# A change to a kernel

A Trainium2 kernel in raw Bass. Each change is traced through the code before it is run; then its result is given, and at the end why.

## The inputs

From the reference program:

~~~python
kernel_name = 'mk_decoder_postln_d1_seqx_r4_bd1d26'
~~~

The reference program's inputs, by name, type and shape:

~~~text
x: float32 [16, 256, 256]
ctx_1024: float32 [16, 256, 256]
L0_attn_wq: float32 [256, 256]
L0_attn_bq: float32 [256]
L0_attn_wk: float32 [256, 256]
L0_attn_bk: float32 [256]
L0_attn_wv: float32 [256, 256]
L0_attn_bv: float32 [256]
L0_attn_wo: float32 [256, 256]
L0_attn_bo: float32 [256]
L0_attn_w1: float32 [16, 256]
L0_attn_b1: float32 [256]
L0_attn_w2: float32 [256, 16]
L0_attn_b2: float32 [16]
L0_attn_hadamard: float32 [8, 8]
L0_attn_rot: float32 [16, 8, 3]
L0_xattn_wq1: float32 [16, 16, 16]
L0_xattn_wk1: float32 [16, 16, 16]
L0_xattn_wq2: float32 [16, 16, 16]
L0_xattn_wk2: float32 [16, 16, 16]
L0_xattn_wv: float32 [16, 16, 16]
L0_xattn_wo: float32 [256, 256]
L0_xattn_gain: float32 []
L0_ffn_router_w: float32 [256, 4]
L0_ffn_router_b: float32 [4]
L0_ffn_load_balancer: float32 [4]
L0_ffn_sw_w1: float32 [256, 1024]
L0_ffn_sw_w3: float32 [256, 1024]
L0_ffn_sw_w2: float32 [1024, 256]
L0_ffn_me_eq_w: float32 [256, 256]
L0_ffn_me_eq_b: float32 [256]
L0_ffn_me_wv: float32 [256, 256]
L0_ffn_me_bv: float32 [256]
L0_ffn_me_wo: float32 [256, 256]
L0_ffn_me_bo: float32 [256]
L0_ffn_me_c1w: float32 [256, 512]
L0_ffn_me_c1b: float32 [512]
L0_ffn_me_c2w: float32 [512, 256]
L0_ffn_me_c2b: float32 [256]
L0_ffn_ce_syn_w: float32 [256, 256]
L0_ffn_ce_syn_b: float32 [256]
L0_ffn_ce_wv: float32 [256, 256]
L0_ffn_ce_bv: float32 [256]
L0_ffn_ce_wo: float32 [256, 256]
L0_ffn_ce_bo: float32 [256]
L0_ffn_ce_n1g: float32 [256]
L0_ffn_ce_n1b: float32 [256]
L0_ffn_ce_f1w: float32 [256, 512]
L0_ffn_ce_f1b: float32 [512]
L0_ffn_ce_f2w: float32 [512, 256]
L0_ffn_ce_f2b: float32 [256]
L0_ffn_ce_n2g: float32 [256]
L0_ffn_ce_n2b: float32 [256]
L0_ffn_ce_gen_w: float32 [256, 256]
L0_ffn_ce_gen_b: float32 [256]
L0_ffn_ml_w1: float32 [256, 1024]
L0_ffn_ml_b1: float32 [1024]
L0_ffn_ml_w2: float32 [1024, 256]
L0_ffn_ml_b2: float32 [256]
~~~

## The kernel

This version passes the check below. Parts that the changes do not touch are left out, as marked.

~~~python
from contextlib import ExitStack
from concourse import mybir
F32 = mybir.dt.float32
F32R = mybir.dt.float32r
ALU = mybir.AluOpType
ACT = mybir.ActivationFunctionType
AX = mybir.AxisListType
NP = 8
TOK = 512
EPS = 1e-5
SPARE = 163840
TWO_PI = 6.283185307179586
# ... lines 13 to 25 left out
    def wait_ge(self, sem, count):
        if count > self.at.get(sem.name, 0):
            self.e.wait_ge(sem, count)
            self.at[sem.name] = count
# ... lines 30 to 32 left out
        self.w, self.sem = w, sem
    def done(self, ins):
        ins.then_inc(self.sem, 1)
        self.counts[self.sem.name] = self.counts.get(self.sem.name, 0) + 1
    def wait(self):
        self.w.wait_ge(self.sem, self.counts.get(self.sem.name, 0))
# ... lines 39 to 43 left out
    def wait(self):
        if self.last:
            self.w.wait_ge(*self.last[0])
    def done(self, ins, sem):
        ins.then_inc(sem, 1)
        self.counts[sem.name] = self.counts.get(sem.name, 0) + 1
        self.last[:] = [(sem, self.counts[sem.name])]
class Place:
    def __init__(self, M, at):
        self.M, self.at = M, at
# ... lines 54 to 66 left out
def f32(ap):
    return ap.bitcast(F32)
# ... lines 69 to 76 left out
class Mem:
    def __init__(self, nc, ctx, a, out):
        self.nc, self.ctx, self.a, self.out = nc, ctx, a, out
        self.PP = [ctx.enter_context(nc.psum_tensor(f"ps{i}", [128, 2, 512], F32)) for i in range(4)]
        self.P = [self.PP[i // 2][:, i % 2, :] for i in range(8)]
# ... lines 82 to 93 left out
        self.free = {}
        self.d_const = self.sem("d_const")
        self.dve_seq = self.sem("dve_seq")
        self.pool_seq = self.sem("pool_seq")
    def sem(self, name):
        return self.ctx.enter_context(self.nc.semaphore(name))
# ... lines 100 to 121 left out
def phase_a(M):
    nc, a, P, PP, X1, C, ident, nhalf = M.nc, M.a, M.P, M.PP, M.X1, M.C, M.ident, M.nhalf
    NIT = 2 * NP
    NJ = 4 * NIT
    put = Place(M, 0)
    XT = put("XT", [128, 2, TOK])
    XH = [put(f"XH{i}", [128, 2, 2, TOK], F32R) for i in range(2)]
    wqk = put("wqk", [128, 2, 2, 2, 256], F32R)
    QS0 = put("QS", [128, 2, 3, TOK], F32R)
    QS1 = Place(M, SPARE)("QS1", [128, 2, 3, TOK], F32R)
    ST = {i: put(f"ST{i}", [128, 8, TOK], F32R) for i in (1, 2, 0)}
    H1 = [put(f"H1_{i}", [128, 2, TOK]) for i in range(8)]
    EE = put("EE", [128, 4, TOK])
# ... lines 135 to 142 left out
    SQ = put("SQ", [128, TOK])
# ... lines 144 to 173 left out
    M.spare = SPARE
# ... lines 175 to 226 left out
    pool_seq = M.pool_seq
# ... lines 228 to 288 left out
    def sync(e, first, step):
        w = Passed(e)
        def load_x(p):
            w.wait_ge(dve_x, 2 * p)
            w.wait_ge(dve_xs, p)
            dma(e, XT[:, :, :], xT[:, :, p * TOK:(p + 1) * TOK], d_xt)
# ... lines 295 to 355 left out
    def tensor(e, first, step):
        w = Passed(e)
        def busy(b, n):
            for i in range(n):
                mm(e, P[b][:, :], wqk[:, 1, 0, 0, 0:128], XH[0][:, 0, 0, :], True, True)
# ... lines 361 to 474 left out
        free = M.free
# ... lines 476 to 487 left out
        free[6] = project(1, 0, 6, free0)
        free[7] = project(1, 1, 7, free1)
        busy(0, 8)
        for J in PERIODS:
# ... lines 492 to 525 left out
            for r in range(2, 4):
                if J < NJ:
                    if J == 0 and r == 3:
                        w.wait_ge(*free[6])
                        busy(6, 3)
# ... lines 531 to 604 left out
    def vector(e, first, step):
        w = Passed(e)
        seq = Chain(w, dve_seq)
        def split_x(p, k):
# ... lines 609 to 612 left out
            elif k == 1:
                w.wait_ge(dve_x, 2 * p + 1)
                e.tensor_tensor(XH[p % 2][:, :, 1, :], XT[:, :, :], f32(XH[p % 2][:, :, 0, :]), ALU.subtract).then_inc(dve_x, 1)
# ... lines 616 to 628 left out
        def project(n, c, b):
# ... lines 630 to 637 left out
            e.scalar_tensor_tensor(out=QS[:, c, 1, :], in0=P[b][:, :], scalar=bias, in1=f32(QS[:, c, 0, :]),
                                   op0=ALU.add, op1=ALU.subtract).then_inc(dve_qs, 1)
# ... lines 640 to 658 left out
        def split_w(k, landed):
# ... lines 660 to 662 left out
            e.tensor_tensor(wqk[:, k, 1, :, :], raw[:, k, :, :], f32(wqk[:, k, 0, :, :]), ALU.subtract).then_inc(dve_wqk, 1)
# ... lines 664 to 715 left out
        for J in PERIODS:
# ... lines 717 to 770 left out
            if p is not None:
# ... lines 772 to 777 left out
                e.tensor_tensor(RC[:, 0, :], RC[:, 0, :], RC[:, 1, :], ALU.subtract).then_inc(dve_tx, 1)
# ... lines 779 to 797 left out
            if norm_due(J):
                p, tiles = norm_due(J)
                w.wait_ge(pool_rs, p + 1)
                for v in tiles:
                    t = e.tensor_scalar(X1[:, 4 * p + v, :], X1[:, 4 * p + v, :], AG[:, v, 0:1], RS[:, v:v + 1], ALU.subtract, ALU.mult)
                if v == 3:
                    t.then_inc(dve_nrm, 1)
    def gpsimd(e, first, step):
        w = Passed(e)
        one = Serial(w)
        one.done(e.memset(zero[:, :], 0.0), pool_zero)
        one.done(e.memset(nhalf[:, :], -0.5), pool_seq)
# ... lines 810 to 818 left out
        for J in PERIODS:
# ... lines 820 to 823 left out
            if p is not None:
# ... lines 825 to 828 left out
                one.done(e.tensor_scalar(RS[:, :], AG[:, :, 1], EPS, None, ALU.add), pool_seq)
# ... lines 830 to 835 left out
            if J in (NJ + 3, NJ + 4):
                p = POOL_NORM
                for v in (0, 1) if J == NJ + 3 else (2, 3):
                    one.wait()
                    one.done(e.tensor_scalar(X1[:, 4 * p + v, :], X1[:, 4 * p + v, :], AG[:, v, 0:1], RS[:, v:v + 1], ALU.subtract, ALU.mult),
                             pool_nrm if v == 3 else pool_seq)
# ... lines 842 to 844 left out
LEAD = 14
SECOND_VALUES = (25, 29, 31, 33)
NU = 4 * NP
NB = 2 * NP
NS = 8 * NU
LAST_STEP = NS + 51
BUSY = {-11: 3, -10: 1, -9: 1, -8: 1, -7: 1, -6: 1, -5: 1, -4: 2, -3: 1, -2: 1}
def phase_b(M, a_end):
    nc, a, P, PP, X1, ident, nhalf = M.nc, M.a, M.P, M.PP, M.X1, M.ident, M.nhalf
    put = Place(M, 0)
    KS = put("KS", [128, 2, 3, 2, TOK], F32R)
    CH0 = put("CH0", [128, 2, 2, TOK], F32R)
    CR1 = put("CR1", [128, 2, TOK])
    bv = put("bdv", [128, 2, 128])
    put("gap_v", [128, 256])
    XF = put("XF", [128, TOK])
    XS = put("XSb", [128, 2, 3, TOK], F32R)
    wo = put("wob", [128, 2, 2, 256], F32R)
    KT0 = put("KT0", [128, 4, 2, TOK], F32R)
    PX = [put(f"PX{i}", [128, 2, 2, 256]) for i in range(3)]
    OT = [put(f"OT{i}", [128, 2, 256]) for i in range(2)]
    KT = [KT0, put("KT1", [128, 4, 2, TOK], F32R)]
    VT0 = put("VT0", [128, 4, 16, 32])
    QT1 = put("QT1", [128, 4, 2, 256], F32R)
    CH = [CH0, put("CH1", [128, 2, 2, TOK], F32R)]
    PR = put("PR", [128, 2, 16, 16])
    OC = put("OC", [128, 2, 8, 16])
    OQ = put("OQ", [128, 16, 16])
    VT = [VT0, put("VT1", [128, 4, 16, 32])]
    ones = put("ones_b", [4, 2, TOK], F32R)
    NR0 = put("NR0", [32, 256], F32R)
    OH = put("OH", [128, 2, 2, 2, 2, 128], F32R)
    ON = Place(M, 156928)("ON", [128, 2, 128])
    put = Place(M, M.spare)
    CR = [put("CR0", [128, 2, TOK]), CR1]
    put.at = M.spare + 4160
    bd = put("bd", [128, 5, 2, 128])
    wor = put("wor", [128, 2, 256])
    put.at = M.spare + 4160
    QT = [put("QT0", [128, 4, 2, 256], F32R), QT1]
    NM = [put(f"NM{i}", [128, 2, 2, 2, 4]) for i in range(2)]
    NS2 = [put(f"NS2_{i}", [128, 8, 2, 4], F32R) for i in range(2)]
    NR = [NR0, put("NR1", [32, 256], F32R)]
    ngain = put("ngain", [128, 1])
    gains = put("gains", [128, 1])
    kones = put("kones_b", [4, 2])
    ZR = put("ZR", [128, 2, 4, 2])
    VM = put("VM", [128, 16])
    VR = put("VR", [128, 16])
    G = put("G", [128, 2, 2, 2, 128], F32R)
# ... lines 895 to 901 stand in the diff
    ctxT = a["ctxT"].rearrange("(c p) t -> p c t", c=2)
    T = {}
    n = 0
    for name, wd in (("me_c1w", 512), ("me_wo", 256), ("ce_wvT", 256), ("ce_wo", 256), ("me_wv", 256),
                     ("me_eqB", 258), ("ce_synT", 256), ("router_w", 4), ("ce_gen_w", 256), ("ce_f1w", 512)):
        T[name] = FB[:, n:n + 2 * wd].rearrange("p (k n) -> p k n", k=2)
        n += 2 * wd
    R1 = FB[:, n:n + 516].rearrange("p (k n) -> p k n", k=2)
    R2 = FB[:, n + 516:n + 1028].rearrange("p (k n) -> p k n", k=2)
    RI, ROWS = FB[:, n + 1028:n + 1540].rearrange("p (k n) -> p k n", k=2), FB[:, n + 1028:n + 1540]
    n += 1540
    SR = FB[:, n:n + 64].rearrange("p (k m) -> p k m", k=2)
    vc = FB[:, n + 64:n + 192].rearrange("p (v k m) -> p v k m", v=2, k=2)
    v2 = FB[:, n + 192:n + 256].rearrange("p (k m) -> p k m", k=2)
    vb = FB[:, n + 256:n + 518]
    bv2 = vb[:, 0:4].rearrange("p (k m) -> p k m", k=2)
    bo32, n1b = [vb[:, 4 + 64 * i:68 + 64 * i].rearrange("p (k m) -> p k m", k=2) for i in range(2)]
    sums, spread, BS = vb[:, 132:134], vb[:, 134:262], T["me_eqB"].rearrange("p k n -> p (k n)")[:, 0:512]
    PRODUCTS = ((RI, T["ce_wvT"], T["ce_wo"], 256, 0), (R1, T["me_wv"], T["me_eqB"], 258, 0), (Wce, T["ce_synT"], RI, 256, 2),
                (R2, T["me_wo"], R1, 258, 4), None, (Wme, R2, T["me_c1w"], 512, 8))
    d_w = M.sem("b_w")
    d_ones = M.sem("b_ones")
    d_cr = M.sem("b_cr")
    d_ld = [[M.sem(f"b_ld{i}_{h}") for h in range(4)] for i in range(2)]
    d_mr = [M.sem(f"b_mr{i}") for i in range(2)]
    d_T = M.sem("b_T")
    d_V = M.sem("b_V")
    pe_g = M.sem("b_pe_g")
    pe_k = M.sem("b_pe_k")
    pe_x = M.sem("b_pe_x")
    pe_v = M.sem("b_pe_v")
    pe_max = M.sem("b_pe_max")
    pe_rows = M.sem("b_pe_rows")
    pe_st = M.sem("b_pe_st")
    pe_pv = M.sem("b_pe_pv")
    pe_o = M.sem("b_pe_o")
    pe_n = M.sem("b_pe_n")
    pe_out = M.sem("b_pe_out")
    pe_fold = M.sem("b_pe_fold")
    act_g = M.sem("b_act_g")
    act_k = M.sem("b_act_k")
    act_x = M.sem("b_act_x")
    act_vt = M.sem("b_act_vt")
    act_nr = M.sem("b_act_nr")
    act_ex = M.sem("b_act_ex")
    act_ot = M.sem("b_act_ot")
    act_oq = M.sem("b_act_oq")
    act_oh = M.sem("b_act_oh")
# ... lines 950 to 955 stand in the diff
    dve_vr = M.sem("b_dve_vr")
    dve_oh = M.sem("b_dve_oh")
    dve_x2 = M.sem("b_dve_x2")
    dve_ag = M.sem("b_dve_ag")
    dve_fold = M.sem("b_dve_fold")
    dve_seq = M.dve_seq
    pool_vt = M.sem("b_pool_vt")
    pool_c = M.sem("b_pool_c")
    pool_ks = M.sem("b_pool_ks")
    pool_xs = M.sem("b_pool_xs")
    pool_oc = M.sem("b_pool_oc")
    pool_on = M.sem("b_pool_on")
    pool_nrm = M.sem("b_pool_nrm")
    pool_seq = M.pool_seq
    LATE = {NP - 2: 55, NP - 1: 87}
    def stats_due(s):
        for p, at in LATE.items():
            for v, k in enumerate((0, 12, 14, 16)):
                if s == at + k:
                    return 0, p, v
        for v in range(4):
            p = due(s, 57 + 2 * v, 32, NP)
            if p is not None:
                return 1, p, v
        return None
    def sums_due(s):
        for p, at in LATE.items():
            if s == at + 24:
                return 0, p
        p = due(s, 65, 32, NP)
        return None if p is None else (1, p)
    def scale_due(s):
        for p, at in LATE.items():
            for v, k in enumerate((37, 39, 53, 55)):
                if s == at + k:
                    return 0, p, v
        for v in range(4):
            p = due(s, 68 + 2 * v, 32, NP)
            if p is not None:
                return 1, p, v
# ... lines 996 to 1013 left out
    def k_due(s):
        for m in range(2):
            B = due(s, 8 * m - 37, 16, NB)
            if B is not None and B != 2:
                return B, m
            if s == 3 + 4 * m:
                return 2, m
        return None
# ... lines 1022 to 1031 left out
    def out_due(s):
        for b in range(2):
# ... lines 1034 to 1037 left out
            if s == NS + 11 + 12 * b:
                return NP - 1, b, (0, 1)
        return None
    def turn_o_due(s):
        for f in range(2):
            u = due(s, 5 + 4 * f, 8, NU)
            if u is not None:
                return u, f
        return None
    def values_due(s):
        return due(s, 2, 2, 4 * NU)
    def rows_due(s):
        return due(s, -5, 8, NU)
    def turn_n_due(s):
        return NU - 1 if s == NS + 13 else due(s, 23, 8, NU - 1)
    def ctx_due(s):
        return 2 if s == 5 else 1 if s == -36 else s // 32 + 2 if s in range(32, 32 + 32 * (NP - 3), 32) else None
    def split_due(s, k):
        return 1 if s == 2 * k - 4 else s // 32 + 2 if s in range(2 * k + 18, 2 * k + 18 + 32 * (NP - 2), 32) else None
    def fold_due(s):
        return 13 if s == NS + 2 else due(s, NS - 12, 1, 13)
    def sync(e):
        w = Passed(e)
        def load_ctx(p):
            w.wait_ge(pool_c, 4 * (p - 1))
            w.wait_ge(pe_v, 4 * (p - 1))
            if p == 1:
                after(w, "stack")
            dma(e, CR[p % 2][:, :, :], ctxT[:, :, p * TOK:(p + 1) * TOK], d_cr)
        def ones_rows(i):
            w.wait_ge(dve_w, 5)
            if i:
                after(w, "w2")
            else:
                after_stack(w, 14)
            for g in range(2):
                dma(e, f32(KT[i][64 * g + 48:64 * g + 52, :, :, :]).rearrange("r i m t -> r i (m t)"),
                    f32(ones[:, :, :]).rearrange("r m t -> r (m t)").unsqueeze(1).to_broadcast([4, 4, 1024]), d_ones)
        def load(B, i):
            p, c = B // 2, B % 2
            if B == 0:
                after_stack(w, 14)
                w.wait_ge(dve_w, 4)
                w.wait_ge(pe_g, 1)
# ... lines 1082 to 1087 stand in the diff
                h = 2 * i + g
                dma(e, f32(k[64 * g:64 * g + 48, i, :, :]).rearrange("r m t -> r (m t)"),
                    f32(KS[16 * h:16 * h + 16, c, :, :, :]).rearrange("d l m t -> d (l m t)"), d_ld[B % 2][i])
                if B:
                    w.wait_ge(pool_xs, 3 * B + 3)
                    dma(e, f32(q[64 * g:64 * g + 48, i, :, :]).rearrange("r b t -> r (b t)"), f32(XS[16 * h:16 * h + 16, c, :, :]), d_ld[B % 2][i])
        def put_maxima(u):
            q, b = QT[u // 2 % 2], u % 2
            w.wait_ge(act_nr, u + 1)
            w.wait_ge(pe_st, 8 * (u - 4) + 8)
            for g in range(2):
                dma(e, f32(q[64 * g + 48:64 * g + 52, :, b, :]), f32(NR[u % 2][16 * g:16 * g + 16, :]), d_mr[u % 2])
        def load_fold():
            for i in range(4):
                w.wait_ge(d_ld[0][i], 64 * NP)
                w.wait_ge(d_ld[1][i], 64 * NP)
            w.wait_ge(pe_v, 4 * NP)
            for name in T:
                dma(e, T[name], a[name].rearrange("(c p) n -> p c n", c=2), d_T)
            w.wait_ge(d_ones, 80)
            for o, name in ((vb, "vb"), (vc, "vc"), (v2, "v2"), (br[:, :, :], "br"), (cols[:, :], "cols")):
                dma(e, o, a[name], d_V)
            dma(e, BC[:, 0, :], a["BC"][:, 0, :], d_V)
        def first_queries():
            w.wait_ge(dve_w, 4)
            w.wait_ge(pe_g, 1)
            w.wait_ge(pool_xs, 3)
            for i in range(4):
                for g in range(2):
                    h = 2 * i + g
                    dma(e, f32(QT[0][64 * g:64 * g + 48, i, :, :]).rearrange("r b t -> r (b t)"), f32(XS[16 * h:16 * h + 16, 0, :, :]), d_ld[0][i])
        def first(i):
            if i == 0:
                load_ctx(0)
            elif i == 1:
                dma(e, bd[:, :, :, :], a["bdw"], d_w)
            else:
                dma(e, wor[:, :, :], a["xwoT"].rearrange("(c p) n -> p c n", c=2), d_w)
                dma(e, kones[:, :], a["kones"], d_ones)
        def step(s):
            if s == -33:
                first_queries()
            u = due(s, -4, 8, NU)
            if u is not None:
                put_maxima(u)
            p = ctx_due(s)
            if p is not None:
                load_ctx(p)
            for i in range(4):
                B = due(s, 3 * i - 23, 16, NB)
                if B is not None:
                    load(B, i)
            for i, at in enumerate((-16, -6)):
                if s == at:
                    ones_rows(i)
            if s == NS - 28:
                load_fold()
        return first, step
    def tensor(e):
        w = Passed(e)
        free = M.free
        low = P[6][:, 0:256]
        def busy(n, b=4):
            if not n:
                return
            if b == 6:
                w.wait_ge(*free[6])
            w.wait_ge(a_end["tanh"], 16 * 2 * NP)
            w.wait_ge(dve_g, 1)
            w.wait_ge(pool_c, 1)
            for i in range(n):
                mm(e, P[b], G[:, 0, 0, 0, :], CH0[:, 0, 0, :], True, True)
        def prep_k(B, m):
            p, c = B // 2, B % 2
            w.wait_ge(dve_g, 1)
# ... lines 1163 to 1169 stand in the diff
            if p < NP - 2:
                w.wait_ge(*a_end["nrm"](p))
            else:
                w.wait_ge(pool_nrm, scaled(True, p))
            w.wait_ge(*free[6])
            for i in range(4):
                t = e.transpose(P[6][:, 128 * i:128 * i + 128], X1[:, 4 * p + i, 128 * c:128 * c + 128], ident)
            t.then_inc(pe_x, 1)
            free[6] = (act_x, B + 1)
        def prep_v(p, i):
            w.wait_ge(dve_w, 2)
            w.wait_ge(d_cr, 16 * (p + 1))
            w.wait_ge(*free[6])
            for c in range(2):
                t = mm(e, low[:, 128 * c:128 * c + 128], CR[p % 2][:, c, 128 * i:128 * i + 128], bv[:, c, :], c == 0, True)
            t.then_inc(pe_v, 1)
            free[6] = (act_vt, 4 * p + i + 1)
        def maxima(s):
            u, i, qc = s // 8, s % 8 // 2, s % 2
            B, b = u // 2, u % 2
            k, q = KT[B % 2], QT[B % 2]
            w.wait_ge(dve_red, s - 1)
            w.wait_ge(a_end["tanh"], 16 * 2 * NP)
            w.wait_ge(d_ld[B % 2][i], 64 * (B // 2 + 1))
            for g in range(2):
                t = mm(e, PP[qc][:, g, :].rearrange("p (m n) -> p m n", m=2), q[64 * g:64 * g + 48, i, b, 128 * qc:128 * qc + 128],
                       k[64 * g:64 * g + 48, i, :, 256 * b:256 * b + 256], True, True)
            t.then_inc(pe_max, 1)
        def rows(u):
            w.wait_ge(dve_ns, 2 * u + 2)
            w.wait_ge(*free[6])
            for qc in range(2):
                t = e.transpose(low[0:32, 128 * qc:128 * qc + 128], f32(NS2[u % 2][:, 4 * qc:4 * qc + 4, :, :]).rearrange("p g l n -> p (g l n)"), ident)
            t.then_inc(pe_rows, 1)
            free[6] = (act_nr, u + 1)
        def scores(s):
            u, i, m = s // 8, s % 8 // 2, s % 2
            B, b = u // 2, u % 2
            k, q = KT[B % 2], QT[B % 2]
            w.wait_ge(d_ones, 80)
            w.wait_ge(d_mr[u % 2], 32 * (u // 2 + 1))
            w.wait_ge(act_ex, s)
            for kc in range(2):
                for g in range(2):
                    t = mm(e, P[4 + g][:, 256 * kc:256 * kc + 256], k[64 * g:64 * g + 52, i, m, 256 * b + 128 * kc:256 * b + 128 * kc + 128],
                           q[64 * g:64 * g + 52, i, b, :], kc == 0, True)
            t.then_inc(pe_st, 1)
# ... lines 1217 to 1256 left out
        def fold(f):
            b = f % 2 if f < 12 else f - 8
            if f >= 12:
                w.wait_ge(act_ex, NS)
            w.wait_ge(d_T, 160)
            w.wait_ge(d_V, 96)
            w.wait_ge(dve_red, NS)
            w.wait_ge(dve_fold, f - 1)
            if f < 12 and PRODUCTS[f // 2]:
                dst, left, right, n, there = PRODUCTS[f // 2]
                c = f % 2
                w.wait_ge(dve_fold, there)
                for k in range(2):
                    t = mm(e, P[b][:, 0:n], left[:, k, 128 * c:128 * c + 128], right[:, k, :], k == 0, k == 1)
            elif f == 8:
                w.wait_ge(dve_fold, 2)
                for v in range(4):
                    k = v % 2
                    t = mm(e, P[b][32 * v:32 * v + 32, 0:256], vc[:, v // 2, k, :], (RI, T["ce_wo"])[v // 2][:, k, :], True, True)
                for k in range(2):
                    t = mm(e, P[b][32 * k:32 * k + 32, 256:512], v2[:, k, :], T["ce_gen_w"][:, k, :], False, True)
            elif f == 9:
                w.wait_ge(dve_fold, 9)
                mm(e, P[b][:, 0:256], spread, ROWS[:, 0:256], True, True)
                t = mm(e, P[b][:, 256:512], spread[0:64, :], ROWS[0:64, 256:512], False, True)
            elif f == 12:
                for v in range(4):
                    k = v % 2
                    t = mm(e, P[b][32 * v:32 * v + 32, :], (SR, n1b)[v // 2][:, k, :], T[("me_c1w", "ce_f1w")[v // 2]][:, k, :], True, True)
            else:
                w.wait_ge(dve_fold, 13)
                for c in range(4):
                    t = mm(e, P[b][:, 2 * c:2 * c + 2], BS[:, 128 * c:128 * c + 128], sums, c == 0, True)
            t.then_inc(pe_fold, 1)
        def first():
            w.wait_ge(d_w, 32)
            w.wait_ge(*free[7])
            for m in range(2):
                for c in range(2):
                    t = mm(e, P[7][:, 128 * (2 * m + c):128 * (2 * m + c) + 128], bd[:, 2 * m + 1, c, :], bd[:, 2 * m, c, :], m == 0 and c == 0, True)
            t.then_inc(pe_g, 1)
# ... lines 1298 to 1305 stand in the diff
                busy(1, 6)
            if s == 16:
# ... lines 1308 to 1313 stand in the diff
            if v is not None:
                values(v)
            u = rows_due(s)
            if u is not None:
                rows(u)
            o = turn_o_due(s)
            if o is not None:
                turn_o(*o)
            u = turn_n_due(s)
            if u is not None:
                turn_n(u)
            k = k_due(s)
            if k is not None:
                prep_k(*k)
            B = x_due(s)
            if B is not None:
                prep_x(B)
            v = v_due(s)
            if v is not None:
                prep_v(*v)
            o = out_due(s)
            if o is not None:
                output(*o)
            f = fold_due(s)
            if f is not None:
                fold(f)
        return first, step
    def scalar(e):
        w = Passed(e)
        maps = P[7].rearrange("p (m c n) -> p m c n", m=2, c=2)
        low, low7 = P[6][:, 0:256], P[7][:, 0:256]
        def first():
            w.wait_ge(pe_g, 1)
            for c in range(2):
                t = e.activation(G[:, :, c, 0, :], maps[:, :, c, :], ACT.Copy)
            t.then_inc(act_g, 1)
        def step(s):
            if s == FIRST_STEP:
                after(w, "xs", "stack")
            v = values_due(s - 1)
            if v is not None:
                f = v % 4 // 2
                w.wait_ge(pe_pv, v + 1)
                w.wait_ge(pe_o, 2 * (v // 4 - 1) + f + 1)
                w.wait_ge(dve_gain, 1)
                e.activation(OT[f][:, v % 2, :], P[6][:, 0:256], ACT.Copy, bias=0.0, scale=gains[:, 0:1]).then_inc(act_ot, 1)
            u = rows_due(s - 1)
            if u is not None:
                w.wait_ge(pe_rows, u + 1)
                w.wait_ge(d_mr[u % 2], 32 * (u // 2))
                e.activation(NR[u % 2][:, :], low[0:32, :], ACT.Copy).then_inc(act_nr, 1)
            B = x_due(s - 1)
            if B is not None:
                w.wait_ge(pe_x, B + 1)
                w.wait_ge(pool_xs, 3 * B)
                e.activation(XF[:, :], P[6], ACT.Copy).then_inc(act_x, 1)
            v = v_due(s - 1)
            if v is not None:
                p, i = v
                w.wait_ge(pe_v, 4 * p + i + 1)
                w.wait_ge(pool_vt, 1 + min(p, 1))
                w.wait_ge(pe_pv, 16 * (p - 1))
                e.activation(VT[p % 2][:, i, :, 0:16], low.rearrange("p (h e) -> p h e", h=16), ACT.Copy).then_inc(act_vt, 1)
            u = turn_n_due(s - 1)
            if u is not None:
                p, c, b = u // 4, u // 2 % 2, u % 2
                w.wait_ge(pe_n, u + 1)
                w.wait_ge(pe_out, 4 * (p - 1) + 2 * b + 2)
                after(w, "attend")
                e.activation(OH[:, b, c, 0, :, :], low7.rearrange("p (q t) -> p q t", q=2), ACT.Copy).then_inc(act_oh, 1)
            k = k_due(s - 1)
# ... lines 1385 to 1392 stand in the diff
                w.wait_ge(pool_on, u)
                e.activation(OQ[:, :, :], OC[:, :, :, :].rearrange("p q h e -> p (q h) e"), ACT.Square, bias=0.0, scale=0.25).then_inc(act_oq, 1)
            if 0 <= s < NS:
                w.wait_ge(pe_st, s + 1)
                w.wait_ge(pe_pv, (s - 3) // 2 + 1)
                w.wait_ge(dve_w, 4)
                e.activation(PX[s % 3][:, :, :, :], PP[2][:, :, :].rearrange("p g (c q) -> p g c q", c=2), ACT.Exp, bias=0.0, scale=0.25).then_inc(act_ex, 1)
        return first, step
    def vector(e):
        w = Passed(e)
        seq = Chain(w, dve_seq)
        maps = P[7].rearrange("p (m c n) -> p m c n", m=2, c=2)
        v7 = P[7].rearrange("p (q n e) -> p q n e", q=2, e=32)
        low, low7 = P[6][:, 0:256], P[7][:, 0:256]
        def first():
            w.wait_ge(act_g, 1)
            for c in range(2):
                t = e.tensor_tensor(G[:, :, c, 1, :], maps[:, :, c, :], f32(G[:, :, c, 0, :]), ALU.subtract)
            t.then_inc(dve_g, 1)
        def signed_gains():
            w.wait_ge(M.d_const, 32)
            seq.done(e.tensor_scalar(ngain[:, :], M.gcol[:, :], -1.0, None, ALU.mult))
            seq.wait()
            e.scalar_tensor_tensor(out=gains[:, :], in0=M.const("second"), scalar=ngain[:, 0:1], in1=M.const("others"),
                                   op0=ALU.mult, op1=ALU.add).then_inc(dve_gain, 1)
        def center_values():
            after(w, "stack")
            w.wait_ge(d_w, 32)
            w4 = bd[:, 4, :, :].rearrange("p c (h e) -> p (c h) e", e=16)
            seq.done(e.tensor_reduce(VM[:, :], w4, AX.X, ALU.add))
            seq.wait()
            seq.done(e.tensor_scalar(VM[:, :], VM[:, :], 1.0 / 16, None, ALU.mult))
            seq.wait()
            e.tensor_tensor(bv[:, :, :].rearrange("p c (h e) -> p (c h) e", e=16), w4, VM[:, :].unsqueeze(2).to_broadcast([128, 16, 16]),
                            ALU.subtract).then_inc(dve_w, 2)
        def step(s):
            o = out_due(s - 1)
            if o is not None:
                p, b, halves = o
                n = len(halves)
                tile = 4 * p + 2 * b + halves[0]
                w.wait_ge(pe_out, tile + n)
                x2 = X1[:, tile:tile + n, :]
                e.tensor_tensor(x2, x2, P[6][:, 0:256 * n].rearrange("p (v f) -> p v f", v=n), ALU.add).then_inc(dve_x2, n)
            o = turn_o_due(s - 1)
            if o is not None:
                u, f = o
                w.wait_ge(pe_o, 2 * u + f + 1)
                seq.done(e.reciprocal(ZR[:, :, :, :].rearrange("p q h m -> p q (h m)"), v7[:, :, :, 16]))
                seq.wait()
                w.wait_ge(pool_oc, u)
                after(w, "combine")
                e.tensor_tensor(PR[:, :, 8 * f:8 * f + 8, :], v7[:, :, :, 0:16],
                                ZR[:, :, :, :].rearrange("p q h m -> p q (h m)").unsqueeze(3).to_broadcast([128, 2, 8, 16]), ALU.mult).then_inc(dve_pr, 1)
            t = s + LEAD
            if 0 <= t < NS:
                u, i, qc = t // 8, t % 8 // 2, t % 2
                w.wait_ge(pe_max, t + 1)
                e.tensor_reduce(NM[u % 2][:, qc, :, :, i], PP[qc][:, :, :].rearrange("p g (m k) -> p g m k", m=2),
                                AX.X, ALU.max, negate=True).then_inc(dve_red, 1)
                if t % 8 == 7:
                    ns, nm = NS2[u % 2], NM[u % 2][:, :, :, :, :].rearrange("p q g m i -> p (q g m) i")
                    w.wait_ge(dve_red, t + 1)
                    w.wait_ge(pe_rows, u - 1)
                    e.tensor_copy(ns[:, :, 0, :], nm).then_inc(dve_ns, 1)
                    w.wait_ge(dve_ns, 2 * u + 1)
                    e.tensor_tensor(ns[:, :, 1, :], nm, f32(ns[:, :, 0, :]), ALU.subtract).then_inc(dve_ns, 1)
            u = due(s, 15, 8, NU)
            if u is not None:
# ... lines 1462 to 1467 stand in the diff
                after_stack(w, 13)
                e.tensor_copy(wo[:, :, 0, :], wor[:, :, :]).then_inc(dve_w, 1)
                w.wait_ge(dve_w, 3)
                e.tensor_tensor(wo[:, :, 1, :], wor[:, :, :], f32(wo[:, :, 0, :]), ALU.subtract).then_inc(dve_w, 1)
            if s == -25:
                signed_gains()
            if s == -26:
                w.wait_ge(d_ones, 16)
                e.tensor_copy(ones[:, :, :], kones[:, :].unsqueeze(2).to_broadcast([4, 2, TOK])).then_inc(dve_w, 1)
            u = turn_n_due(s - 1)
            if u is not None:
                c, b = u // 2 % 2, u % 2
                w.wait_ge(act_oh, u + 1)
                e.tensor_tensor(OH[:, b, c, 1, :, :], low7.rearrange("p (q t) -> p q t", q=2), f32(OH[:, b, c, 0, :, :]), ALU.subtract).then_inc(dve_oh, 1)
            n = stats_due(s)
            if n is not None:
                i, p, v = n
                if i:
                    w.wait_ge(dve_x2, 4 * p + 4)
                else:
                    after(w, "attend")
                seq.done(e.bn_stats(BN[i][:, v, :], X1[:, 4 * p + v, :]))
            n = sums_due(s)
            if n is not None:
                i, p = n
                seq.wait()
                if p != (0 if i else NP - 2):
                    w.wait_ge(pool_nrm, scaled(not i, p - 1))
                for v in range(4):
                    t = e.bn_aggr(AG[i][:, v, :], BN[i][:, v, :])
                t.then_inc(dve_ag, 1)
            f = fold_due(s - 1)
            if f is not None:
                o = P[f % 2 if f < 12 else f - 8]
                w.wait_ge(pe_fold, f + 1)
                if 4 <= f < 6:
                    c = f % 2
                    router = T["router_w"][:, c, :]
                    w.wait_ge(pool_c, 4 * NP)
                    e.tensor_copy(Wce[:, 0, c, 256:260], router)
                    seq.done(e.tensor_copy(Wce[:, 0, c, 0:256], o[:, 0:256]))
                    seq.wait()
                    e.tensor_tensor(Wce[:, 1, c, 256:260], router, f32(Wce[:, 0, c, 256:260]), ALU.subtract)
                    t = e.tensor_tensor(Wce[:, 1, c, 0:256], o[:, 0:256], f32(Wce[:, 0, c, 0:256]), ALU.subtract)
                elif 10 <= f < 12:
# ... lines 1513 to 1515 left out
                    t = e.tensor_tensor(Wme[:, 1, c, :], o, f32(Wme[:, 0, c, :]), ALU.subtract)
# ... lines 1517 to 1535 left out
                    t = e.tensor_copy(BS, o)
                else:
                    c8 = cols[:, 0:8].rearrange("p (x c) -> p c x", x=2)
                    t = e.tensor_tensor(c8, c8, o[:, 0:8].rearrange("p (c x) -> p c x", x=2), ALU.add)
                t.then_inc(dve_fold, 1)
        return first, step
    def gpsimd(e):
        w = Passed(e)
        one = Serial(w)
        def split_ctx(p, k):
            c = k // 2
            hi = CH[p % 2][:, c, 0, :]
            one.wait()
            if k % 2 == 0:
                w.wait_ge(d_cr, 16 * (p + 1))
                w.wait_ge(pe_v, 4 * (p - 1))
                if p == 1:
                    after(w, "combine")
                if p == 2:
                    w.wait_ge(pe_st, 17)
                one.done(e.tensor_copy(hi, CR[p % 2][:, c, :]), pool_c)
            else:
                one.done(e.tensor_tensor(CH[p % 2][:, c, 1, :], CR[p % 2][:, c, :], f32(hi), ALU.subtract), pool_c)
        def clear_vt(i):
            one.wait()
            one.done(e.memset(VT[i][:, :, :, 16:32], 1.0), pool_vt)
        def first():
            after(w, "xs", "stack")
            for k in range(4):
                split_ctx(0, k)
        def step(s):
            if s == -16:
                after(w, "w2")
                clear_vt(0)
            if s == 20:
                after(w, "attend")
                clear_vt(1)
            for k in range(4):
                p = split_due(s, k)
                if p is not None:
                    split_ctx(p, k)
# ... lines 1577 to 1592 stand in the diff
                w.wait_ge(act_x, B + 1)
                for i in range(4):
                    w.wait_ge(d_ld[B % 2][i], 64 * ((B - 2) // 2 + 1))
                after_stack(w, 13)
                one.wait()
                one.done(e.tensor_copy(xs[:, 0, :], XF[:, :]), pool_xs)
                one.wait()
                one.done(e.tensor_tensor(xs[:, 1, :], XF[:, :], f32(xs[:, 0, :]), ALU.subtract), pool_xs)
                one.wait()
                one.done(e.tensor_copy(xs[:, 2, :], f32(xs[:, 0, :])), pool_xs)
            u = due(s, 11, 8, NU)
            if u is not None:
                w.wait_ge(dve_pr, 2 * u + 2)
                one.wait()
                one.done(e.tensor_tensor(OC[:, :, :, :].rearrange("p q h e -> p (q h) e"), PR[:, :, 0::2, :].rearrange("p q h e -> p (q h) e"),
                                         PR[:, :, 1::2, :].rearrange("p q h e -> p (q h) e"), ALU.add), pool_oc)
            u = due(s, 15, 8, NU)
            if u is not None:
                w.wait_ge(dve_vr, u + 1)
                one.wait()
                one.done(e.tensor_scalar(VR[:, :], VR[:, :], EPS, None, ALU.add), pool_seq)
                one.wait()
                one.done(e.tensor_tensor(VR[:, :], VR[:, :], nhalf[:, 0:16], ALU.pow), pool_seq)
                w.wait_ge(pe_n, u)
                one.wait()
                one.done(e.tensor_tensor(ON[:, :, :].rearrange("p q (h e) -> p (q h) e", e=16), OC[:, :, :, :].rearrange("p q h e -> p (q h) e"),
                                         VR[:, :].unsqueeze(2).to_broadcast([128, 16, 16]), ALU.mult), pool_on)
            n = sums_due(s - 1)
            if n is not None:
                i, p = n
                w.wait_ge(dve_ag, summed(not i, p))
                one.wait()
                one.done(e.tensor_scalar(RS[i][:, :], AG[i][:, :, 1], EPS, None, ALU.add), pool_seq)
                one.wait()
                one.done(e.tensor_tensor(RS[i][:, :], RS[i][:, :], nhalf[:, 0:4], ALU.pow), pool_seq)
            n = scale_due(s)
            if n is not None:
                i, p, v = n
                one.wait()
                one.done(e.tensor_scalar(X1[:, 4 * p + v, :], X1[:, 4 * p + v, :], AG[i][:, v, 0:1], RS[i][:, v:v + 1],
                                         ALU.subtract, ALU.mult), pool_nrm if v == 3 else pool_seq)
        return first, step
    M.br = br
    ends = {"gathered": [(d_ld[i % 2][i // 2], 64 * NP) for i in range(8)], "values": pe_pv, "scores": pe_st, "projected": (pe_v, 4 * NP),
# ... lines 1637 to 1681 left out
def phase_c(M, b_end):
    nc, a, P, X1, ident, nhalf = M.nc, M.a, M.P, M.X1, M.ident, M.nhalf
# ... lines 1684 to 1691 left out
    NTh = Place(M, 0)("NTh", [128, 2, TOK], F32R)
    put = Place(M, 36864)
    NTl = put("NTl", [128, 2, TOK], F32R)
    put = Place(M, 41568)
# ... lines 1696 to 1699 left out
    put = Place(M, 42176)
    GF = [put(f"GF{i}", [128, TOK]) for i in range(2)]
    put = Place(M, 49344)
# ... lines 1703 to 1711 left out
    put = Place(M, 176192)
    XH = [Place(M, 65536)("XC0", [128, 2, 2, TOK], F32R), put("XC1", [128, 2, 2, TOK], F32R)]
    TT = put("TT", [128, 8, 4, 32])
    XR = put("XR", [128, 2, TOK])
    NN = Place(M, 81920)("NN", [128, 4, 256])
    RR = Place(M, 86016)("RR", [128, 4, 256])
    put = Place(M, 90112)
    GH = [put(f"GH{i}", [128, 2, TOK], F32R) for i in range(4)]
# ... lines 1720 to 1760 left out
    pool_seq = M.pool_seq
# ... lines 1762 to 1793 left out
    def sync(e):
# ... lines 1795 to 1803 left out
        def early(s):
# ... lines 1805 to 1811 left out
            if s == 243:
                w.wait_ge(b_end["scores"], 240)
            if s == 258:
                w.wait_ge(b_end["scores"], 256)
# ... lines 1816 to 1847 left out
        free = M.free
        free[0] = free[1] = (b_end["folds"], 12)
# ... lines 1850 to 1992 left out
    def scalar(e):
        w = Passed(e)
        def load_x():
            w.wait_ge(b_end["scores"], 240)
            for c, b in enumerate(IN_BANKS):
                w.wait_ge(pe_x, c + 1)
                e.activation(XH[0][:, c, 0, :], P[b], ACT.Copy).then_inc(act_x, 1)
        def next_x(j):
# ... lines 2001 to 2003 left out
            for c in range(2):
                e.activation(as_turned(XH[j % 2][:, c, 0, :]), turned(c), ACT.Copy).then_inc(act_x, 1)
        def take(name, q):
            hi, raw = W[name, q][:, 0, :, :], RAW[name, q][:, :, :]
            landed(w, name, q)
            if name in ("ce_f1w", "ce_gen_w"):
                w.wait_ge(d_tc, 64)
                v = 0 if name == "ce_f1w" else 1
                for k in range(2):
                    t = e.activation(hi[:, k, :], raw[:, k, :], ACT.Copy, bias=0.0, scale=gc[:, v, k:k + 1])
            else:
                t = e.activation(hi, raw, ACT.Copy)
            t.then_inc(act_w, 1)
        def work(j, i):
# ... lines 2018 to 2033 left out
            if i == (5 if j else 6):
# ... lines 2035 to 2038 left out
                for c in range(2):
                    if j:
                        e.activation(as_turned(NTh[:, c, :]), turned(c), ACT.Copy).then_inc(act_nt, 1)
                    else:
                        w.wait_ge(pe_nt, c + 1)
                        e.activation(NTh[:, c, :], P[7 - c], ACT.Copy).then_inc(act_nt, 1)
            if i == turned_due(j):
                w.wait_ge(pe_a, 24 * j + 12)
                w.wait_ge(d_turn, 256 * r_turn(j))
                for c in range(2):
                    e.activation(as_turned(NTh[:, c, :]), turned(c), ACT.Copy).then_inc(act_gt, 1)
# ... lines 2050 to 2063 left out
    def vector(e):
        w = Passed(e)
        seq = Chain(w, dve_seq)
        def load_x():
            for c, b in enumerate(IN_BANKS):
                w.wait_ge(act_x, c + 1)
                e.tensor_tensor(XH[0][:, c, 1, :], P[b], f32(XH[0][:, c, 0, :]), ALU.subtract).then_inc(dve_x, 1)
        def next_x(j):
            hi, lo = XH[j % 2][:, :, 0, :], XH[j % 2][:, :, 1, :]
            for c in range(2):
                w.wait_ge(act_x, 2 * j + c + 1)
                e.tensor_tensor(as_turned(lo[:, c, :]), turned(c), f32(as_turned(hi[:, c, :])), ALU.subtract).then_inc(dve_x, 1)
# ... lines 2076 to 2087 left out
        def take(name, q):
# ... lines 2089 to 2095 left out
            if name in ("ce_f1w", "ce_gen_w"):
                v = 0 if name == "ce_f1w" else 1
                for k in range(2):
                    t = e.scalar_tensor_tensor(out=lo[:, k, :], in0=raw[:, k, :], scalar=gc[:, v, k:k + 1], in1=f32(hi[:, k, :]),
                                               op0=ALU.mult, op1=ALU.subtract)
            else:
                t = e.tensor_tensor(lo, raw, f32(hi), ALU.subtract)
# ... lines 2103 to 2131 left out
        def center(q, X):
            w.wait_ge(pool_rs, q + 1)
            for v in range(4):
                t = e.tensor_scalar(X[:, v, :], X[:, v, :], AG[:, v, 0:1], RS[:, v:v + 1], ALU.subtract, ALU.mult)
# ... lines 2136 to 2156 left out
        def route2(j):
# ... lines 2158 to 2164 left out
            e.tensor_tensor(LS[:, :, :], LS[:, :, :], SS[:, :].unsqueeze(2).to_broadcast([128, 4, 4]), ALU.subtract).then_inc(dve_ls, 1)
# ... lines 2166 to 2171 left out
        def low_n(j):
            for c in range(2):
                w.wait_ge(act_nt, 2 * j + c + 1)
                if j:
                    e.tensor_tensor(as_turned(NTl[:, c, :]), turned(c), f32(as_turned(NTh[:, c, :])), ALU.subtract).then_inc(dve_nt, 1)
                else:
                    e.tensor_tensor(NTl[:, c, :], P[7 - c], f32(NTh[:, c, :]), ALU.subtract).then_inc(dve_nt, 1)
        def low_r(j):
            for c in range(2):
                w.wait_ge(act_gt, 2 * j + c + 1)
                e.tensor_tensor(as_turned(NTl[:, c, :]), turned(c), f32(as_turned(NTh[:, c, :])), ALU.subtract).then_inc(dve_gt, 1)
# ... lines 2183 to 2217 left out
        def work(j, i):
# ... lines 2219 to 2226 left out
            w.wait_ge(b_end["scores"], 256)
# ... lines 2228 to 2230 left out
            e.tensor_tensor(h[:, 1, :], g[:, :], f32(h[:, 0, :]), ALU.subtract).then_inc(dve_h, 1)
# ... lines 2232 to 2292 left out
        def rest():
# ... lines 2294 to 2316 left out
            for u, part in enumerate(LAST_PARTS):
                w.wait_ge(pool_rs, 3 * NP + u)
                for v in part:
                    t = e.tensor_scalar(x1[:, v, :], x1[:, v, :], AG[:, v, 0:1], RS[:, v:v + 1], ALU.subtract, ALU.mult)
                t.then_inc(dve_ctr, 1)
        return early, rest
    def gpsimd(e):
        w = Passed(e)
        one = Serial(w)
        def take(name, q):
# ... lines 2327 to 2329 left out
            one.done(e.tensor_copy(hi, raw), pool_seq)
            one.wait()
            one.done(e.tensor_tensor(lo, raw, f32(hi), ALU.subtract), pool_w)
        def low(name, q):
            w.wait_ge(act_w, [*CHUNK_TAKES.values()].index((name, q)) + 1)
            k = RAW[name, q].shape[1]
            for i in range(k):
                one.wait()
                one.done(e.tensor_tensor(W[name, q][:, 1, i, :], RAW[name, q][:, i, :], f32(W[name, q][:, 0, i, :]), ALU.subtract),
                         pool_seq if i + 1 < k else pool_w)
        def root(q):
# ... lines 2341 to 2343 left out
            one.done(e.tensor_scalar(RS[:, :], AG[:, :, 1], EPS, None, ALU.add), pool_seq)
# ... lines 2345 to 2360 left out
        def rest():
# ... lines 2362 to 2364 left out
            for u, part in enumerate(LAST_PARTS):
# ... lines 2366 to 2369 left out
                one.done(e.tensor_scalar(rs, ag, EPS, None, ALU.add), pool_seq)
# ... lines 2371 to 2376 left out
        M = Mem(nc, ctx, a, out)
# ... lines 2378 to 2437 left out
    def put(name, v):
        at, n = CONST[name]
        c[:, at:at + n] = v
# ... lines 2441 to 2529 left out
~~~

## The check

Each version is built for the chip and then run in the instruction-level simulator with its race detector on. The run must end, and the outputs must be finite and agree with the reference within bounds. A version can fail by a data race, a semaphore race, a deadlock, NaN or inf, wrong values, a read of memory that it has not written, or a refusal by the build. The simulator fills memory that was never written with NaN and refuses most reads of bytes that still belong to an earlier tile.

## Change 1, to the kernel above

~~~diff
--- before.py
+++ after.py
@@ -895,7 +895,6 @@
     BN = [put(f"BNb{i}", [128, 4, 6]) for i in range(2)]
     AG = [put(f"AGb{i}", [128, 4, 2]) for i in range(2)]
     RS = [put(f"RSb{i}", [128, 4]) for i in range(2)]
-    KR = put("KR", [128, TOK])
     FB = Place(M, 0)("FB", [128, 9228])
     br = Place(M, 143360)("br", [128, 3, 256])
     cols, BC, Wce, Wme = M.cols, M.BC, M.Wce, M.Wme
@@ -950,6 +949,7 @@
     dve_g = M.sem("b_dve_g")
     dve_gain = M.sem("b_dve_gain")
     dve_w = M.sem("b_dve_w")
+    dve_ks = M.sem("b_dve_ks")
     dve_red = M.sem("b_dve_red")
     dve_ns = M.sem("b_dve_ns")
     dve_pr = M.sem("b_dve_pr")
@@ -1082,6 +1082,7 @@
             if B == 1:
                 after(w, "w2")
             w.wait_ge(pool_ks, 2 * B + 2)
+            w.wait_ge(dve_ks, 2 * B + 2)
             w.wait_ge(pe_st, 16 * (B - 2) + 8 + 2 * i + 2)
             k, q = KT[B % 2], QT[B % 2]
             for g in range(2):
@@ -1163,7 +1164,7 @@
             w.wait_ge(pool_c, 4 * p + 2 * c + 2)
             w.wait_ge(*free[7])
             mm3(e, P[7], G[:, m, c, 0, :], G[:, m, c, 1, :], CH[p % 2][:, c, 0, :], CH[p % 2][:, c, 1, :], True, True).then_inc(pe_k, 1)
-            free[7] = (act_k, 2 * B + m + 1)
+            free[7] = (dve_ks, 2 * B + m + 1)
         def prep_x(B):
             p, c = B // 2, B % 2
             w.wait_ge(M.d_const, 32)
@@ -1298,8 +1299,6 @@
             free[7] = (dve_g, 1)
         def step(s):
             busy(BUSY.get(s, 0))
-            if 0 <= s + LEAD < NS:
-                maxima(s + LEAD)
             if s in (0, 1):
                 busy(2, 4 + 2 * s)
             if s == 2:
@@ -1308,6 +1307,8 @@
                 busy(4, 6)
             if 0 <= s < NS:
                 scores(s)
+            if 0 <= s + LEAD < NS:
+                maxima(s + LEAD)
             if s == 13:
                 busy(2, 6)
             v = values_due(s)
@@ -1385,8 +1386,9 @@
             if k is not None:
                 B, m = k
                 w.wait_ge(pe_k, 2 * B + m + 1)
-                w.wait_ge(pool_ks, 2 * B + m)
-                e.activation(KR[:, :], P[7], ACT.Copy).then_inc(act_k, 1)
+                for i in range(4):
+                    w.wait_ge(d_ld[B % 2][i], 64 * ((B - 2) // 2 + 1))
+                e.activation(KS[:, B % 2, 0, m, :], P[7], ACT.Copy).then_inc(act_k, 1)
             u = due(s, 14, 8, NU)
             if u is not None:
                 w.wait_ge(pool_oc, u + 1)
@@ -1462,6 +1464,11 @@
                 w.wait_ge(act_oq, u + 1)
                 w.wait_ge(pool_on, u)
                 e.tensor_reduce(VR[:, :], OQ[:, :, :], AX.X, ALU.add).then_inc(dve_vr, 1)
+            k = k_due(s - 1)
+            if k is not None:
+                B, m = k
+                w.wait_ge(act_k, 2 * B + m + 1)
+                e.tensor_tensor(KS[:, B % 2, 2, m, :], P[7], f32(KS[:, B % 2, 0, m, :]), ALU.subtract).then_inc(dve_ks, 1)
             if s == -45:
                 center_values()
             if s == -38:
@@ -1577,16 +1584,9 @@
             k = k_due(s - 2)
             if k is not None:
                 B, m = k
-                ks = KS[:, B % 2, :, m, :]
                 w.wait_ge(act_k, 2 * B + m + 1)
-                for i in range(4):
-                    w.wait_ge(d_ld[B % 2][i], 64 * ((B - 2) // 2 + 1))
                 one.wait()
-                one.done(e.tensor_copy(ks[:, 0, :], KR[:, :]), pool_seq)
-                one.wait()
-                one.done(e.tensor_tensor(ks[:, 2, :], KR[:, :], f32(ks[:, 0, :]), ALU.subtract), pool_seq)
-                one.wait()
-                one.done(e.tensor_copy(ks[:, 1, :], f32(ks[:, 0, :])), pool_ks)
+                one.done(e.tensor_copy(KS[:, B % 2, 1, m, :], f32(KS[:, B % 2, 0, m, :])), pool_ks)
             B = x_due(s - 2)
             if B is not None:
                 xs = XS[:, B % 2, :, :]
~~~

### Trace

**Step 1, the hunks.**
1. `KR` (2048 bytes, last `put` in the spare region) goes.
2. New semaphore `dve_ks`.
3. `load(B, i)` adds a wait `dve_ks >= 2B+2` beside `pool_ks`.
4. `prep_k` sets `free[7]` to `(dve_ks, 2B+m+1)` instead of `act_k`; bank 7.
5. `maxima(s + LEAD)` leaves the top of PE's `step` (banks 0-3).
6. It comes back after `scores(s)`.
7. ACT: the wait on `pool_ks` goes, four `d_ld` waits come in, and the copy writes `KS[:, B%2, 0, m, :]`.
8. DVE: a new subtract of bank 7 and KS slot 0 into KS slot 2, incrementing `dve_ks`.
9. Pool: only the copy of slot 0 into slot 1 remains, incrementing `pool_ks`.

**Step 2, operands and space.** Bank 7 is [128,512] fp32 and `KS[:, c, l, m, :]` is [128,512]. ACT may read PSUM and write SBUF. DVE takes one PSUM input and one SBUF input, within the one-PSUM-tensor rule in the Trainium skill's PSUM page. Pool's copy is SBUF only, so the PSUM ban is kept. Nothing follows `KR` in its `put` chain; `FB` and `br` have fixed addresses, so no address moves. No printed line still names `KR`.

**Step 3, values in KS.** Before: slot 0 = rounded K, slot 2 = K minus slot 0, slot 1 = copy of slot 0. Now ACT rounds into slot 0, DVE subtracts from the same untouched bank 7, and Pool copies. `load` gathers `d l m t` in the same layout. The values keep their meaning.

**Step 4, does anything overwrite bank 7 before DVE reads it?** Chain: `pe_k` → ACT copy, `act_k` → DVE waits `act_k >= 2B+m+1`, `dve_ks` → next `free[7]` waiter. ACT and DVE reads are ordered by `act_k`, so they do not collide in the bank. Counts: B=0,m=0 gives 1; B=0,m=1 gives 2; B=2,m=0 gives 5; B=15,m=1 gives 32. DVE emits in `k_due` order at steps -36, -28, -20, -12, 4, 8, 12, 20, ..., 212, matching. The bodies of `turn_o` and `turn_n` are left out; printed `prep_k` uses `*free[7]`.

**Step 5, can ACT overwrite KS while a gather reads it?** For B=0,1 the threshold is 64*0 = 0, with no earlier user in this phase. For B=2 ACT waits `d_ld[0][i] >= 64`. The contributions for B=0 are two k DMAs in `load(0,i)` plus two in `first_queries`, 4*16 = 64, so only the full sum meets it. `load(2,i)` cannot add early, since it waits `pool_ks >= 6`. B=15 waits `d_ld[1][i] >= 448` = 64*7, loads 1 through 13. DVE and Pool writes to slots 2 and 1 follow `act_k`, hence follow these waits. Old reads of slot 0 by DVE and Pool precede the gather, because `load` waits both `dve_ks` and `pool_ks`; `d_ld` then covers them.

**Step 6, does a gather read slot 2 too soon?** Pool no longer writes slot 2, and `pool_ks` alone would not cover it. `w.wait_ge(dve_ks, 2 * B + 2)` closes it for both m. `load_fold` writes into `FB`, within bytes 0-36911, after every `d_ld` reaches 512, which follows the last KS access.

**Step 7, KS against phase A.** KS lies at 0-24575, over `XT`, both `XH` and half of `wqk`. ACT now writes it first, at step -36. ACT waits `pe_k >= 1`; PE matmuls complete in program order, so earlier reads of `XH` and `wqk` by PE are finished. The DVE reads of `XT` raised `dve_x`, feeding the projections, or `dve_xs`, and ACT passed `after(w, "xs", "stack")` at `FIRST_STEP`. The body of `after` is left out, but `CH0` over `wqk` is guarded by the same pair. Pool's writes come even later, after `act_k`.

**Step 8, does the DVE wait close a circle?** Take s=4 (B=2, m=0). DVE first does the reduction t=18, needing `maxima(18)` from PE step 4. PE step 4 needs `act_ex >= 4`, from ACT step 3, and `dve_red >= 17`, from DVE step 3. Then DVE waits `act_k >= 5`, from ACT step 4, which needs `prep_k(2,0)` of PE step 3 and `load(0,i)` from sync steps -23 to -14. The next bank 7 user is `turn_o` at PE step 5, so DVE step 4 can complete. For B=2,m=1: prep at 7, DVE at 8, `turn_o` at 9. Last: prep at 211, DVE 212, `turn_o` at 213. ACT's `rows` item in step 4 needs PE's `rows` of step 3, issued before `prep_k`. No cycle.

**Step 9, ACT's `d_ld` wait.** For B it stands at step 16B-36 or later. The last gather of B-2 is sync step 16B-46, waiting on `pe_st` 16B-48, i.e. scores from step 16B-49. `maxima` for B-2 already needed the gathers from step 16B-46. ACT therefore blocks on nothing younger than itself. In `load(0,0)` at -23, `dve_ks >= 2` comes from DVE step -28; the DVE items at -45, -38 and -26 need no result of that load.

**Step 10, scores before maxima.** `scores(8u)` needs `put_maxima(u)`, from `rows(u)` at 8u-5, from DVE's reduction t=8u+7 at step 8u-7, from `maxima` in that same step. Still seven steps ahead. For u=0 steps -14 to -7 suffice, where no scores run. In the last trips, `maxima(255)` sits in step 241 and scores run alone afterwards.

**Step 11, does a `pe_st` count lose cover over a maxima read?** `pe_st >= 240` formerly covered `maxima(253)`, now only up to 252. The consumer at 240 writes `XC0` at 65536-73727. Adding up: `KT0` is 57344-73727, so this is its i=2,3. `KT0` serves even B, last t=239, issued in step 225. `maxima(253)` reads `KT1` and `QT1`, which scores up to 255 still need. `load`'s and `put_maxima`'s counts trail the maxima reads by whole blocks. Phase C's sync loads at 243 are left out, but could not free those buffers at 240 either.

**Step 12, `CH0` and the dummy matmuls.** Pool's split for p=2 waits `pe_st >= 17`, that is `scores(16)`; the `busy` calls at 13 and 16 stand before that in PE order. Banks of `scores` (4, 5) and `maxima` (0-3) are disjoint.

**Step 13, Pool's serial chain.** The sole copy is preceded by `one.wait()` and counts `pool_ks` once per (B, m), as before. Dropped `pool_seq` increments are counted dynamically by `Serial`.

**Step 14, weighing.** No fault found. The riskiest new access is DVE's late read of bank 7 together with its write of KS slot 2; `free[7] = (dve_ks, 2 * B + m + 1)` and `w.wait_ge(dve_ks, 2 * B + 2)` close them. What remains open is in omitted lines: other bank 7 users and the total of semaphores. The forecast is that the version passes.

Verdict before the run: it passes the check (chance of passing: 89 in 100).

### Result

The version passed the check. It also gave the right result on a Trainium2 chip.

## Why change 1 passed

A near version failed with a data race:

~~~text
PsumBankConflict: PSUM bank conflict (core 0): Activation READ(ps2) and the earlier PE WRITE(ps2) both use PSUM bank 4, partitions 0-31, and nothing orders them: the earlier instruction is PE instruction #1549 and engine Activation is only synchronized with PE instructions through #1545.
Prior Instruction I-11878 :  PE Matmult out=[dt.float32@ps2_set:[[1024, 128], [1, 512]]] in=[dt.float32r@CH0_set:[[2048, 128], [1, 512]], dt.float32r@G_set:[[1024, 128], [1, 128]]] start_tensor_calc=True stop_tensor_calc=True tile_size=(128, 128) tile_position=(0, 0) 
[cut]
~~~

From that version to this one:

~~~diff
--- before.py
+++ after.py
@@ -1300,4 +1300,8 @@
         def step(s):
             busy(BUSY.get(s, 0))
+            if s in (0, 1):
+                busy(2, 4 + 2 * s)
+            if s == 2:
+                busy(1, 6)
             if s == 16:
                 busy(4, 6)
@@ -1306,8 +1310,4 @@
             if 0 <= s + LEAD < NS:
                 maxima(s + LEAD)
-            if s in (0, 1):
-                busy(2, 4 + 2 * s)
-            if s == 2:
-                busy(1, 6)
             if s == 13:
                 busy(2, 6)
~~~

The break would come most easily in PE's `step`, where the order of bank 4 writes matters. `scores(s)` writes `P[4]` and `P[5]`, and ACT's `Exp` reads both through `PP[2]`; its only wait on the writes of these banks is `pe_st >= s + 1`. Any later PE write to bank 4 must follow that read; `w.wait_ge(act_ex, s)` gives this to the scores, but `busy` has no such wait.

At s = 0, `busy(2, 4 + 2 * s)` writes bank 4. Here it stands before `scores(0)`, so the increment ACT waits for comes after it, and the Trainium skill's TensorE page has matmuls complete in program order. The change moved only `maxima` behind the scores; maxima uses banks 0 to 3.

The near version had `busy` after both. Its message names a PE write of `ps2` fed by `CH0` and `G`, the operands of `busy`, against ACT's read. Four PE instructions follow #1545 up to and including #1549: likely two of `maxima(0 + LEAD)` and the two dummies. The rule is the PSUM page's: two engines on one bank and quadrant need ordering.

The new bank 7 path holds by `free[7] = (dve_ks, 2 * B + m + 1)`, and the gather of slot 2 by `w.wait_ge(dve_ks, 2 * B + 2)`. The near version on a chip: not run.

The trace in hindsight. The forecast was right. Steps 4 to 6 decided it: bank 7 is held until `dve_ks`, and the gather waits for both writers.

Step 8 is false in "`dve_red >= 17`, from DVE step 3": t = 16 brings the count to 17, and that reduction stands in DVE step 2. The absence of a cycle still follows.

Step 12 checked the `busy` calls at 13 and 16 but never `busy(2, 4 + 2 * s)` at s = 0, which writes bank 4, the near version's fault.

Steps 4, 7 and 11 leaned on left-out lines: other bank 7 users, the body of `after`, and phase C's loads. The pass settles those doubts for the simulator, and the correct chip result agrees.

To carry over. When matmuls are reordered within a PE step, place every dummy matmul too: list its bank, and check for every read of that bank, earlier ones included, that the dummy stands before the increment that read waits for, or that PE has waited for that read before the dummy.
